# A change to a kernel

A Trainium2 kernel in Tile for eight cores. Each change is traced through the code before it is run; then its result is given, and at the end why.

## The reference

~~~python
import numpy as np
import jax
import jax.numpy as jnp
def _softmax(x, axis=-1):
    return jax.nn.softmax(x, axis=axis)
def _gelu(x):
    return jax.nn.gelu(x, approximate=True)
def _silu(x):
    return jax.nn.silu(x)
def _sigmoid(x):
    return jax.nn.sigmoid(x)
def _layernorm(x, axis=-1, eps=1e-05):
    m = jnp.mean(x, axis=axis, keepdims=True)
    v = jnp.var(x, axis=axis, keepdims=True)
    return (x - m) / jnp.sqrt(v + eps)
def _scatter_add(tgt, idx, src, axis=0):
    return tgt.at[idx].add(src)
def _segment_sum(src, seg, n):
    return jax.ops.segment_sum(src, seg, n)
kernel_name = 'mk_xattn_ffn_d1_seqx_r8_2c07eb'
def setup_float32(seed: int=0):
    np.random.seed(seed)
    _w = jnp.asarray
    def _rec_inputs():
        import jax
        import jax.numpy as jnp
        _rk = jax.random.key(0)
        x = 7.22e-05 + 1 * jax.random.normal(jax.random.fold_in(_rk, 1), (16, 56, 256), jnp.float32)
        _lenS = 56 - jax.random.randint(jax.random.fold_in(_rk, 7), (16,), 0, max(1, 56 // 4) + 1, jnp.int32)
        _lenS2 = 1500 - jax.random.randint(jax.random.fold_in(_rk, 8), (16,), 0, max(1, 1500 // 4) + 1, jnp.int32)
        _ctx_512P = jax.random.normal(jax.random.fold_in(_rk, 11), (16, 16, 64), jnp.float32)
        _ctx_512c = jax.random.dirichlet(jax.random.fold_in(_rk, 511), 0.3 * jnp.ones((16,), jnp.float32), (16, 1500))
        _ctx_512t = jnp.einsum('bsk,bkd->bsd', _ctx_512c, _ctx_512P)
        _ctx_512t = _ctx_512t * jax.lax.rsqrt(jnp.mean(jnp.square(_ctx_512t)) + 1e-12) * 0.953939
        ctx_512 = -0.000514642 + 1.00011 * (_ctx_512t + 0.3 * jax.random.normal(jax.random.fold_in(_rk, 611), (16, 1500, 64), jnp.float32))
        return (x, ctx_512)
    x, ctx_512 = _rec_inputs()
    def _L0_xattn_setup():
        import jax, jax.numpy as jnp
        import numpy as np
        B, S, H, NH, L = (2, 256, 256, 16, 64)
        HD = H // NH
        key = jax.random.key(0)
        k1, k2, k3, k4, k5 = jax.random.split(key, 5)
        scale = 0.02
        return {'q': jax.random.normal(k1, (B, S, H), dtype=jnp.float32), 'latent_kv': jax.random.normal(k2, (B, S, L), dtype=jnp.float32), 'Wq': jax.random.normal(k3, (H, H), dtype=jnp.float32) * scale, 'Wkv_expand': jax.random.normal(k4, (2 * H, L), dtype=jnp.float32) * scale, 'Wout': jax.random.normal(k5, (H, H), dtype=jnp.float32) * scale}
    _L0_xattn_all = _L0_xattn_setup()
    _L0_xattn_in = {k: v for k, v in _L0_xattn_all.items() if k in ('Wq', 'Wkv_expand', 'Wout')}
    del _L0_xattn_all
    def _L0_ffn_setup():
        import jax, jax.numpy as jnp
        import numpy as np
        EPS = 1e-05
        def _quant_weight(w):
            scale = jnp.mean(jnp.abs(w)) + EPS
            wq = jnp.clip(jnp.round(w / scale), -1.0, 1.0)
            return (wq, scale)
        def _quant_act(x):
            s = jnp.max(jnp.abs(x), axis=-1, keepdims=True) / 127.0 + EPS
            xq = jnp.clip(jnp.round(x / s), -128.0, 127.0)
            return (xq, s)
        def _qlinear(x, w):
            wq, ws = _quant_weight(w)
            xq, xs = _quant_act(x)
            y = jnp.einsum('bsi,oi->bso', xq, wq)
            return y * xs * ws
        key = jax.random.key(0)
        k1, k2, k3, k4 = jax.random.split(key, 4)
        H, I = (256, 1024)
        x = jax.random.normal(k1, (4, 512, H), dtype=jnp.float32)
        w_gate = jax.random.normal(k2, (I, H), dtype=jnp.float32) * (1.0 / np.sqrt(H))
        w_up = jax.random.normal(k3, (I, H), dtype=jnp.float32) * (1.0 / np.sqrt(H))
        w_down = jax.random.normal(k4, (H, I), dtype=jnp.float32) * (1.0 / np.sqrt(I))
        return {'x': x, 'w_gate': w_gate, 'w_up': w_up, 'w_down': w_down}
    _L0_ffn_all = _L0_ffn_setup()
    _L0_ffn_in = {k: v for k, v in _L0_ffn_all.items() if k in ('w_gate', 'w_up', 'w_down')}
    del _L0_ffn_all
    return {'x': x, 'ctx_512': ctx_512, 'L0_xattn_Wq': _L0_xattn_in['Wq'], 'L0_xattn_Wkv_expand': _L0_xattn_in['Wkv_expand'], 'L0_xattn_Wout': _L0_xattn_in['Wout'], 'L0_ffn_w_gate': _L0_ffn_in['w_gate'], 'L0_ffn_w_up': _L0_ffn_in['w_up'], 'L0_ffn_w_down': _L0_ffn_in['w_down']}
def reference_float32(x, ctx_512, L0_xattn_Wq, L0_xattn_Wkv_expand, L0_xattn_Wout, L0_ffn_w_gate, L0_ffn_w_up, L0_ffn_w_down):
    import jax
    import jax.numpy as jnp
    def _L0_xattn_ref(q, latent_kv, Wq, Wkv_expand, Wout):
        import jax, jax.numpy as jnp
        import numpy as np
        B, S, H, NH, L = (2, 256, 256, 16, 64)
        HD = H // NH
        b, sq, _ = q.shape
        sk = latent_kv.shape[1]
        qp = q @ Wq.T
        kv = latent_kv @ Wkv_expand.T
        k, v = jnp.split(kv, 2, axis=-1)
        qh = qp.reshape(b, sq, NH, HD).transpose(0, 2, 1, 3)
        kh = k.reshape(b, sk, NH, HD).transpose(0, 2, 1, 3)
        vh = v.reshape(b, sk, NH, HD).transpose(0, 2, 1, 3)
        inv_sqrt_d = 1.0 / jnp.sqrt(jnp.float32(HD))
        scores = jnp.einsum('bhqd,bhkd->bhqk', qh, kh) * inv_sqrt_d
        causal = jnp.tril(jnp.ones((sq, sk), dtype=bool))
        scores = jnp.where(causal, scores, jnp.finfo(scores.dtype).min)
        attn = jax.nn.softmax(scores, axis=-1)
        out = jnp.einsum('bhqk,bhkd->bhqd', attn, vh)
        out = out.transpose(0, 2, 1, 3).reshape(b, sq, H)
        return out @ Wout.T
    def _L0_ffn_ref(x, w_gate, w_up, w_down):
        import jax, jax.numpy as jnp
        import numpy as np
        EPS = 1e-05
        def _quant_weight(w):
            scale = jnp.mean(jnp.abs(w)) + EPS
            wq = jnp.clip(jnp.round(w / scale), -1.0, 1.0)
            return (wq, scale)
        def _quant_act(x):
            s = jnp.max(jnp.abs(x), axis=-1, keepdims=True) / 127.0 + EPS
            xq = jnp.clip(jnp.round(x / s), -128.0, 127.0)
            return (xq, s)
        def _qlinear(x, w):
            wq, ws = _quant_weight(w)
            xq, xs = _quant_act(x)
            y = jnp.einsum('bsi,oi->bso', xq, wq)
            return y * xs * ws
        gate = jax.nn.silu(_qlinear(x, w_gate))
        up = _qlinear(x, w_up)
        return _qlinear(gate * up, w_down)
    x = x + _L0_xattn_ref(_layernorm(x, axis=-1), ctx_512, L0_xattn_Wq, L0_xattn_Wkv_expand, L0_xattn_Wout)
    x = x + _L0_ffn_ref(_layernorm(x, axis=-1), L0_ffn_w_gate, L0_ffn_w_up, L0_ffn_w_down)
    return x
_drawn_inputs = setup_float32
def setup_float32(seed=0):
    import zlib
    import numpy as np
    out = dict(_drawn_inputs(seed))
    spreads = {}
    factors = {'L0_xattn_Wq': 62.609}
    for name, (base, spread) in spreads.items():
        noise = np.random.default_rng([zlib.crc32(name.encode()), seed]).standard_normal(out[name].shape)
        drawn = base * np.exp(spread * noise) if base else spread * noise
        out[name] = jnp.asarray(drawn.astype(out[name].dtype))
    for name, factor in factors.items():
        out[name] = (out[name] * factor).astype(out[name].dtype)
    return out
def setup_inputs():
    return {k: jnp.asarray(v).astype(jnp.bfloat16) for k, v in setup_float32(0).items()}
def reference(**inputs):
    out = reference_float32(**{k: v.astype(jnp.float32) for k, v in inputs.items()})
    return jax.tree.map(lambda v: v.astype(jnp.bfloat16), out)
~~~

## The kernel

This version passes the check below.

~~~python
import numpy as np
import ml_dtypes
from concourse import mybir
import concourse.bass as bass
import concourse.tile as tile
BF = mybir.dt.bfloat16
F32 = mybir.dt.float32
F16 = mybir.dt.float16
ALU = mybir.AluOpType
ACTF = mybir.ActivationFunctionType
AX = mybir.AxisListType
EPS = 1e-5
NEG = -1.0e30
R16 = 1536.0
RBF = 192.0
C_ID = 0
C_MASK = C_ID + 128
C_HB = C_MASK + 56
C_VB = C_HB + 2
C_EP = C_VB + 2
C_N = 256
def _consts():
    bf = ml_dtypes.bfloat16
    c = np.zeros((128, C_N), np.float32)
    c[:, C_ID:C_ID + 128] = np.eye(128)
    for b in range(2):
        for q in range(56):
            c[64 * b + q, C_MASK + q + 1:C_MASK + 56] = NEG
    p = np.arange(128)
    for h in range(2):
        c[:, C_HB + h] = (p % 32) // 16 == h
    for hh in range(2):
        c[:, C_VB + hh] = p // 64 == hh
    rest = 16.0 * np.sqrt(EPS)
    for r in range(3):
        part = float(np.float32(rest).astype(bf))
        c[r, C_EP] = part
        rest -= part
    return c.astype(bf)
def input_shard_spec():
    c = ("core_a", "core_b", "hbm")
    return {"x": (c, None, None), "ctx_512": (c, None, None),
            "L0_ffn_w_gate": (c, None), "L0_ffn_w_up": (c, None), "L0_ffn_w_down": (None, c)}
def kernel(tc, ins, outs):
    nc = tc.nc
    table = nc.inline_tensor(_consts())
    E = mybir.EngineType
    with (
        tc.sbuf_pool(name="sb", bufs=1) as sb,
        tc.tile_pool(name="psum", bufs=1, space=bass.MemoryType.PSUM) as psum,
        tc.manual_schedule(engines={E.PE, E.DVE, E.Activation, E.Pool}),
    ):
        _Kernel(tc, nc, ins, outs[0], table, sb, psum).run()
class _Kernel:
    def __init__(self, tc, nc, ins, out, table, sb, psum):
        self.tc, self.nc, self.ins, self.out, self.table = tc, nc, ins, out, table
        self.sb, self.psum = sb, psum
        self.n = 0
    def S(self, shape, dt, name=None):
        self.n += 1
        return self.sb.tile(shape, dt, name=name or f"t{self.n}")
    def P(self, bank, dt=F32):
        self.n += 1
        return self.psum.tile([128, 512 if dt == F32 else 1024], dt, name=f"p{bank}_{self.n}", tag=f"bank{bank}")
    def run(self):
        tc, nc, ins, S, P = self.tc, self.nc, self.ins, self.S, self.P
        x, ctx = ins["x"], ins["ctx_512"]
        wq_d, wkv_d, wo_d = ins["L0_xattn_Wq"], ins["L0_xattn_Wkv_expand"], ins["L0_xattn_Wout"]
        wg_d, wu_d, wd_d = ins["L0_ffn_w_gate"], ins["L0_ffn_w_up"], ins["L0_ffn_w_down"]
        cst = S([128, C_N], BF, "cst")
        xp = S([112, 256], BF, "xp")
        cx = S([56, 2, 64], BF, "cx")
        wq = S([128, 2, 256], BF, "wq")
        wkv = S([128, 4, 64], BF, "wkv")
        wo = S([128, 2, 256], BF, "wo")
        wsh = [S([128, 256], BF, f"wsh{i}") for i in range(3)]
        nc.sync.dma_start(out=xp[:], in_=x.rearrange("b s f -> (b s) f"))
        nc.scalar.dma_start(out=cst[:], in_=self.table[:, :])
        nc.sync.dma_start(out=wkv[:], in_=wkv_d.rearrange("(p a) i -> p a i", a=4))
        nc.sync.dma_start(out=wq[:], in_=wq_d.rearrange("(a p) i -> p a i", p=128))
        nc.gpsimd.dma_start(out=cx[:], in_=ctx[:, 0:56, :].rearrange("b k l -> k b l"))
        nc.gpsimd.dma_start(out=wsh[0][:], in_=wg_d[:, :])
        nc.gpsimd.dma_start(out=wsh[1][:], in_=wu_d[:, :])
        nc.gpsimd.dma_start(out=wsh[2][:].rearrange("p (a i) -> p a i", a=2), in_=wd_d.rearrange("(p a) i -> p a i", a=2))
        nc.gpsimd.dma_start(out=wo[:], in_=wo_d.rearrange("(a p) i -> p a i", p=128))
        self.loaded = (cst, xp, cx, wq, wkv, wo, wsh)
        every = [S([128, 8, 256], BF, f"every{c}") for c in range(4)]
        sums = S([128, 9, 3], F32, "sums")
        wall = [S([128, 8, 256], BF, f"wall{i}") for i in range(3)]
        self.shared = (*every, sums, *wall)
        with tc.collective(replica_groups=[list(range(8))], sems=8,
                           shared_outs=[*(t[:] for t in every + wall), sums[:, 0:8]]) as cl:
            self.body(cl)
    def body(self, cl):
        tc, nc, S, P = self.tc, self.nc, self.S, self.P
        cst, xp, cx, wq, wkv, wo, wsh = self.loaded
        every, (sums, *wall) = self.shared[0:4], self.shared[4:]
        ident = cst[:, C_ID:C_ID + 128]
        i112 = ident[0:112, 0:112]
        wz = S([128, 512], BF, "wz")
        nc.vector.memset(wz[:], 0.0)
        ctxT = S([64, 2, 2, 64], BF, "ctxT")
        nc.vector.memset(ctxT[:], 0.0)
        ones = S([128, 128], BF, "ones")
        nc.vector.memset(ones[:], 1.0)
        shf = S([112, 128], F32, "shf")
        nc.vector.memset(shf[:], 0.0)
        onesf = S([128, 128], F32, "onesf")
        nc.vector.memset(onesf[:], 1.0 / 262144.0)
        nc.vector.memset(sums[:, 8, :], EPS * 2048.0)
        neg = S([128, 128], BF, "neg")
        nc.vector.memset(neg[:], -R16)
        xrT = S([128, 2, 2, 64], BF, "xrT")
        nc.vector.memset(xrT[:], 0.0)
        vb = S([128, 2, 8, 34], BF, "vb")
        nc.vector.memset(vb[:], 0.0)
        e = S([128, 16, 64], BF, "e")
        nc.vector.memset(e[:, :, 56:64], 0.0)
        ct = S([128, 2, 258], BF, "ct")
        nc.vector.memset(ct[:, :, 0:256], -1.0 / 256.0)
        nc.vector.memset(ct[:, :, 256:257], 0.0)
        nc.vector.memset(ct[:, :, 257:258], 1.0 / 256.0)
        half = S([128, 1], F32, "half")
        nc.gpsimd.memset(half[:], -0.5)
        bneg = S([128, 1], F32, "bneg")
        nc.gpsimd.memset(bneg[:], -RBF)
        bpos = S([128, 1], F32, "bpos")
        nc.gpsimd.memset(bpos[:], R16)
        for b in range(2):
            nc.gpsimd.tensor_copy(out=shf[:, 64 * b:64 * b + 56], in_=cst[0:112, C_ID + 56 * b:C_ID + 56 * b + 56])
        sc = [P(g) for g in range(3)]
        def busy(t, count, n=512):
            for _ in range(count):
                nc.tensor.matmul(t[:, 0:n], lhsT=wz[:, 0:128], rhs=wz[:, 0:n], start=True, stop=True, skip_group_check=True)
        busy(sc[0], 5), busy(sc[0], 1, 128)
        st = S([112, 6], F32)
        nc.vector.bn_stats(out=st[:], in_=xp[:])
        mv = S([112, 2], F32)
        nc.vector.bn_aggr(out=mv[:], in_=st[:])
        xc = S([112, 256], BF, "xc")
        nc.vector.tensor_scalar(out=xc[:], in0=xp[:], scalar1=mv[:, 0:1], scalar2=None, op0=ALU.subtract)
        vr = S([112, 1], F32)
        nc.gpsimd.tensor_scalar(out=vr[:], in0=mv[:, 1:2], scalar1=16.0, scalar2=16.0 * EPS, op0=ALU.mult, op1=ALU.add)
        rs0 = S([112, 1], F32)
        nc.gpsimd.tensor_tensor(out=rs0[:], in0=vr[:], in1=half[0:112, :], op=ALU.pow)
        for k in range(2):
            nc.gpsimd.tensor_scalar(out=ct[:, k, k * 128:(k + 1) * 128], in0=ident, scalar1=1.0, scalar2=-1.0 / 256.0,
                                    op0=ALU.mult, op1=ALU.add)
        nc.gpsimd.tensor_copy(out=vb[:, :, :, 32:34].rearrange("p b h t -> p (b h) t"),
                              in_=cst[:, None, C_VB:C_VB + 2].to_broadcast([128, 16, 2]))
        idf = S([128, 128], F16, "idf")
        nc.gpsimd.tensor_copy(out=idf[:], in_=ident)
        asum = S([128, 3], F32, "asum")
        junk = S([128, 256], BF, "junk")
        xT = S([128, 2, 112], BF, "xT")
        wkT = S([64, 2, 128], BF, "wkT")
        wvT = S([64, 4, 64], BF, "wvT")
        wqT = S([128, 2, 2, 128], BF, "wqT")
        kTm = S([128, 2, 2, 112], BF, "kTm")
        qT = S([128, 2, 112], BF, "qT")
        rs1 = S([128, 1], F32, "rs1")
        woT = S([128, 2, 258], BF, "woT")
        nmax = S([128, 4, 4], BF, "nmax")
        tot = S([128, 3], F32, "tot")
        ws = S([128, 3], F32, "ws")
        wi = S([128, 3], F32, "wi")
        eT = S([128, 4, 2, 128], BF, "eT")
        wr = [S([128, 256], BF, f"wr{i}") for i in range(3)]
        wt = [S([128, 256], BF, f"wt{i}") for i in range(3)]
        oN = [S([128, 8, 16], BF, f"oN{gg}") for gg in range(2)]
        oT = [S([128, 128], BF, f"oT{gg}") for gg in range(2)]
        rS = [S([128, 4, 2], F32, f"rS{gg}") for gg in range(2)]
        mask_b = cst[:, None, C_MASK:C_MASK + 56].to_broadcast([128, 4, 56])
        t_ = {}
        def s3(g):
            return sc[g][:, 0:224].rearrange("p (h k) -> p h k", h=4)
        def abs_sum(i):
            nc.scalar.activation(out=junk[:], in_=wsh[i][:], func=ACTF.Abs, accum_out=asum[:, i:i + 1])
        def send_sums():
            inc = cl.remote_dma_broadcast_einops(sums[:, 0:8], asum[:], remote_sem=cl.sems[0], repeat="R p f -> S p R f")
            cl.wait_inc(cl.sems[0], inc, acquire=[sums[:, 0:8]])
        def cx_T():
            t_["cx"] = p = P(4, BF)
            for b in range(2):
                nc.tensor.transpose(p[0:64, b * 64:b * 64 + 56], cx[:, b, :], ident[0:56, 0:56])
        def cx_copy():
            nc.scalar.copy(out=ctxT[:, :, :, 0:56],
                           in_=t_["cx"][0:64, 0:128].rearrange("p (b k) -> p b k", b=2)[:, :, None, 0:56].to_broadcast([64, 2, 2, 56]))
        def kv_T(v):
            t_["kv", v] = p = P(6, BF)
            for a in range(4):
                nc.tensor.transpose(p[0:64, a * 64:(a + 1) * 64], wkv[64 * v:64 * v + 64, a, :], ident[64 * v:64 * v + 64, 64 * v:64 * v + 64])
        def wk_copy(o):
            nc.vector.tensor_copy(out=wkT[:, o].rearrange("l (g p a) -> l a g p", g=4, a=4),
                                  in_=t_["kv", 0][0:64, 0:256].rearrange("l (a g o p) -> l o a g p", a=4, g=4, o=2)[:, o])
        def wv_copy():
            nc.scalar.copy(out=wvT[:], in_=t_["kv", 1][0:64, 0:256].rearrange("l (a p) -> l a p", a=4))
        def x_T():
            t_["x"] = p = P(5, BF)
            for k in range(2):
                nc.tensor.transpose(p[:, k * 112:(k + 1) * 112], xc[:, k * 128:(k + 1) * 128], i112)
        def x_copy():
            nc.scalar.copy(out=xT[:], in_=t_["x"][:, 0:224].rearrange("p (a b) -> p a b", a=2))
        def wq_T(k):
            t_["wq", k] = p = P((7, 3)[k], BF)
            for a in range(2):
                nc.tensor.transpose(p[:, a * 128:(a + 1) * 128], wq[:, a, k * 128:(k + 1) * 128], ident)
        def wq_copy(k):
            nc.vector.tensor_copy(out=wqT[:, k].rearrange("l o (g r) -> l o g r", g=4),
                                  in_=t_["wq", k][:, 0:256].rearrange("l (g o r) -> l o g r", g=4, o=2))
        def k_mm():
            t_["k"] = p = P(4)
            for o in range(2):
                nc.tensor.matmul(p[:, o * 112:(o + 1) * 112].rearrange("p (b k) -> p b k", b=2),
                                 lhsT=wkT[:, o], rhs=ctxT[:, :, 0, 0:56], start=True, stop=True)
        def k_mask(o):
            nc.vector.tensor_tensor(out=kTm[:, o], in0=t_["k"][:, None, o * 112:(o + 1) * 112].to_broadcast([128, 2, 112]),
                                    in1=cst[:, C_HB:C_HB + 2, None].to_broadcast([128, 2, 112]), op=ALU.mult)
        def mask_mm(g):
            if g == 3:
                sc.append(P(3))
            nc.tensor.matmul(s3(g), lhsT=ident, rhs=mask_b, start=True, stop=False, skip_group_check=True)
        def q_mm():
            t_["q"] = p = P(5)
            for o in range(2):
                for k in range(2):
                    nc.tensor.matmul(p[:, o * 112:(o + 1) * 112], lhsT=wqT[:, k, o], rhs=xT[:, k, :],
                                     start=(k == 0), stop=(k == 1))
        def q_copy():
            nc.scalar.copy(out=qT[:], in_=t_["q"][:, 0:224].rearrange("p (a b) -> p a b", a=2))
        def rs_mm():
            t_["rs"] = p = P(5)
            nc.tensor.matmul(p[:, 0:1], lhsT=shf[:], rhs=rs0[:], start=True, stop=True)
        def rs_copy():
            nc.vector.tensor_copy(out=rs1[:], in_=t_["rs"][:, 0:1])
        def qk():
            for g in range(4):
                for o in range(2):
                    for b in range(2):
                        nc.tensor.matmul(s3(g)[64 * b:64 * b + 56, 2 * o:2 * o + 2, :],
                                         lhsT=qT[32 * g:32 * g + 32, o, 56 * b:56 * b + 56],
                                         rhs=kTm[32 * g:32 * g + 32, o, :, 56 * b:56 * b + 56],
                                         start=False, stop=False, skip_group_check=True, tile_position=(32 * g, 64 * b))
        def row_max(g):
            nc.vector.tensor_reduce(out=nmax[:, g, :], in_=s3(g), axis=AX.X, op=ALU.max, negate=True)
        def max_mm(g):
            nc.tensor.matmul(s3(g), lhsT=ident, rhs=nmax[:, g, :, None].to_broadcast([128, 4, 56]),
                             start=False, stop=True, skip_group_check=True)
        def exp(g):
            nc.scalar.activation(out=e[:, 4 * g:4 * g + 4, 0:56], in_=s3(g), func=ACTF.Exp, scale=rs1[:])
        def v_mm(b):
            if b == 0:
                t_["v"] = P(7)
            nc.tensor.matmul(t_["v"][:, b * 256:(b + 1) * 256].rearrange("m (p a) -> m p a", a=4),
                             lhsT=ctxT[:, b].rearrange("p a b -> p (a b)"),
                             rhs=wvT[:].rearrange("l a p -> l p a"), start=True, stop=True)
        def v_copy(t):
            nc.vector.tensor_copy(
                out=vb[64 * t:64 * t + 64, :, :, 16 * t:16 * t + 16].rearrange("p b h d -> p (b h) d"),
                in_=t_["v"][64 * t:64 * t + 64, :].rearrange("p (g t d) -> p g t d", t=2, d=16)[:, :, t, :])
        def xr_T():
            t_["xr"] = p = P(6, BF)
            for a in range(2):
                nc.tensor.transpose(p[:, a * 112:(a + 1) * 112], xp[:, a * 128:(a + 1) * 128], i112)
        def xr_copy():
            nc.scalar.copy(out=xrT[:, :, :, 0:56].rearrange("p a b k -> p (a b) k"),
                           in_=t_["xr"][:, 0:224].rearrange("p (a b) -> p a b", a=4))
        def wo_mm(k):
            t_["wo", k] = p = P(4 + k)
            for a in range(2):
                nc.tensor.matmul(p[:, 0:258], lhsT=wo[:, a, k * 128:(k + 1) * 128],
                                 rhs=ct[:, a, :], start=(a == 0), stop=(a == 1))
        def wo_copy(k):
            nc.scalar.copy(out=woT[:, k, :], in_=t_["wo", k][:, 0:258])
        def res_init(d):
            t_["px", d] = px = P(4 + d)
            for k in range(2):
                nc.tensor.matmul(px[:, 0:258], lhsT=xrT[:, k].rearrange("p a b -> p (a b)"), rhs=ct[:, k, :],
                                 start=(k == 0), stop=False, skip_group_check=True)
            nc.tensor.matmul(px[:, 256:257], lhsT=ones[:], rhs=cst[:, C_EP:C_EP + 1], start=False, stop=False, skip_group_check=True)
        def res_add(gg, d):
            nc.tensor.matmul(t_["px", d][:, 0:258], lhsT=oT[gg][:], rhs=woT[:, gg, :], start=False, stop=(gg == 1),
                             skip_group_check=True)
        def w_tot():
            nc.vector.tensor_reduce(out=tot[:], in_=sums[:].rearrange("p r f -> p f r"), axis=AX.X, op=ALU.add)
        def w_mean_mm():
            t_["sw"] = p = P(1)
            nc.tensor.matmul(p[:, 0:3], lhsT=onesf[:], rhs=tot[:], start=True, stop=True)
        def w_scale():
            nc.vector.tensor_copy(out=ws[:], in_=t_["sw"][:, 0:3])
        def w_inv():
            nc.vector.reciprocal(out=wi[:], in_=t_["sw"][:, 0:3])
        def w_round(i, eng):
            eng.tensor_scalar(out=wr[i][:], in0=wsh[i][:], scalar1=wi[:, i:i + 1], scalar2=RBF, op0=ALU.mult, op1=ALU.add)
        def w_T(i):
            if i != 1:
                t_["w", i] = P(i, BF)
            p = t_["w", i - i % 2]
            for k in range(2):
                nc.tensor.transpose(p[:, (i % 2) * 256 + k * 128:(i % 2) * 256 + (k + 1) * 128], wr[i][:, k * 128:(k + 1) * 128], ident)
        def w_sign(i):
            if i == 2:
                o = wt[i][:].rearrange("l (p a) -> l a p", a=2)
                p = t_["w", 2][:, 0:256].rearrange("l (a p) -> l a p", a=2)
            else:
                o = wt[i][:].rearrange("l (a p) -> l a p", p=64)
                p = t_["w", 0][:, 0:512].rearrange("l (a c p) -> l a c p", c=2, p=64)[:, :, i, :]
            nc.scalar.activation(out=o, in_=p, func=ACTF.Sign, bias=bneg[:])
        def w_send(i):
            inc = cl.remote_dma_broadcast_einops(wall[i][:], wt[i][:], remote_sem=cl.sems[1 + i], repeat="R p f -> S p R f")
            cl.wait_inc(cl.sems[1 + i], inc, acquire=[wall[i][:]])
        def e_T(g, bank):
            t_["e", g] = p = P(bank, BF)
            for o in range(2):
                nc.tensor.transpose(p[:, o * 128:(o + 1) * 128],
                                    e[:, 4 * g + 2 * o:4 * g + 2 * o + 2, :].rearrange("p a b -> p (a b)"), ident)
        def e_copy(g):
            nc.vector.tensor_copy(out=eT[:, g], in_=t_["e", g][:, 0:256].rearrange("p (a b) -> p a b", a=2))
        def e_T2():
            t_["e", 0] = p = P(6, BF)
            for g in range(2):
                for o in range(2):
                    nc.tensor.transpose(p[:, (2 * g + o) * 128:(2 * g + o + 1) * 128],
                                        e[:, 4 * g + 2 * o:4 * g + 2 * o + 2, :].rearrange("p a b -> p (a b)"), ident)
        def e_copy2():
            nc.vector.tensor_copy(out=eT[:, 0:2].rearrange("p a b c -> p (a b) c"),
                                  in_=t_["e", 0][:, 0:512].rearrange("p (a b) -> p a b", a=4))
        def av(gg):
            p = P(6 + gg)
            t_["av", gg] = po3 = p[:, 0:136].rearrange("p (h t) -> p h t", h=4)
            for j in range(2):
                for o in range(2):
                    g = 2 * gg + j
                    for b in range(2):
                        nc.tensor.matmul(po3[64 * b:64 * b + 64, j * 2 + o, :], lhsT=eT[:, g, o, 64 * b:64 * b + 64],
                                         rhs=vb[:, b, 2 * g + o, :], start=True, stop=True, skip_group_check=True)
        def av_inv(gg):
            nc.vector.reciprocal(out=rS[gg][:], in_=t_["av", gg][:, :, 32:34])
        def av_norm(gg):
            nc.vector.tensor_tensor(out=oN[gg][:].rearrange("p (h t) d -> p h t d", h=4),
                                    in0=t_["av", gg][:, :, 0:32].rearrange("p h (t d) -> p h t d", t=2),
                                    in1=rS[gg][:, :, :, None].to_broadcast([128, 4, 2, 16]), op=ALU.mult)
        def o_T(gg):
            t_["o", gg] = p = P(6 + gg, BF)
            nc.tensor.transpose(p[:, 0:128], oN[gg][:].rearrange("p h d -> p (h d)"), ident)
        def o_copy(gg):
            nc.vector.tensor_copy(out=oT[gg][:], in_=t_["o", gg][:, 0:128])
        sq = S([128, 257], BF, "sq")
        v2 = S([128, 1], F32)
        sde = S([128, 1], F32)
        def square():
            nc.scalar.activation(out=sq[:], in_=t_["px", 1][:, 0:257], func=ACTF.Square, scale=1.0 / 16.0, accum_out=v2[:])
            nc.scalar.activation(out=sde[:], in_=v2[:], func=ACTF.Sqrt, scale=EPS * EPS)
        def load_table(func):
            nc.scalar.activation(out=S([128, 1], F32)[:], in_=ones[:, 0:1], func=func)
        cx_T(), cx_copy(), kv_T(0), x_T()
        wk_copy(0), wk_copy(1), x_copy()
        wq_T(0), wq_copy(0), wq_T(1), wq_copy(1)
        abs_sum(0), abs_sum(2)
        k_mm()
        mask_mm(0)
        k_mask(0), k_mask(1)
        q_mm(), q_copy()
        mask_mm(1), mask_mm(2), mask_mm(3)
        kv_T(1), wv_copy()
        abs_sum(1), send_sums()
        qk()
        rs_mm()
        xr_T(), xr_copy()
        v_mm(0), v_mm(1)
        row_max(0), rs_copy(), max_mm(0)
        row_max(1), max_mm(1)
        wo_mm(0)
        row_max(2), max_mm(2)
        wo_mm(1)
        row_max(3), max_mm(3)
        for g in range(4):
            exp(g)
        wo_copy(0), wo_copy(1)
        load_table(ACTF.Sqrt)
        v_copy(0), w_tot(), v_copy(1)
        e_T2(), e_copy2()
        w_mean_mm(), w_inv()
        e_T(2, 7), e_copy(2)
        e_T(3, 2), e_copy(3)
        for i in range(3):
            w_round(i, nc.gpsimd)
        av(0), av_inv(0), w_scale(), av_norm(0)
        res_init(0)
        av(1), av_inv(1)
        w_T(0), w_T(1), w_sign(0), w_send(0), w_sign(1), w_send(1)
        o_T(0), av_norm(1), o_copy(0)
        res_init(1)
        o_T(1), o_copy(1)
        res_add(0, 1), res_add(0, 0)
        res_add(1, 1), res_add(1, 0)
        w_T(2)
        square()
        load_table(ACTF.Silu)
        w_sign(2), w_send(2)
        pxd, pxa = t_["px", 0], t_["px", 1]
        pxq = [P(6), P(7)]
        for k in range(2):
            nc.tensor.matmul(pxq[k][:, 0:128], lhsT=ones[0:1, :], rhs=neg[0:1, :], start=True, stop=False, skip_group_check=True)
        busy(P(3), 2)
        mx = S([128, 1], F32)
        nc.vector.tensor_reduce(out=mx[:], in_=pxd[:, 0:256], axis=AX.X, op=ALU.max, apply_absolute_value=True)
        dd = S([128, 1], F32)
        nc.vector.tensor_scalar(out=dd[:], in0=mx[:], scalar1=1.0 / 127.0, scalar2=sde[:], op0=ALU.mult, op1=ALU.add)
        rc = S([128, 1], F32)
        nc.vector.reciprocal(out=rc[:], in_=dd[:])
        ist = S([128, 1], F32)
        nc.vector.reciprocal(out=ist[:], in_=sde[:])
        xqT = S([128, 2, 128], BF, "xqT")
        xq = [S([128, 128], F16, f"xq{k}") for k in range(2)]
        nc.vector.tensor_scalar(out=xq[0][:], in0=pxd[:, 0:128], scalar1=rc[:], scalar2=R16, op0=ALU.mult, op1=ALU.add)
        nc.vector.tensor_scalar(out=xq[1][:], in0=pxd[:, 128:256], scalar1=rc[:], scalar2=R16, op0=ALU.mult, op1=ALU.add)
        sx = S([128, 1], F32)
        nc.vector.tensor_scalar(out=sx[:], in0=ist[:], scalar1=EPS, scalar2=dd[:], op0=ALU.mult, op1=ALU.mult)
        for k in range(2):
            nc.tensor.matmul(pxq[k][:, 0:128], lhsT=xq[k][:], rhs=idf[:], start=False, stop=True, skip_group_check=True)
            nc.vector.tensor_scalar(out=xqT[:, k, :], in0=pxq[k][:, 0:128], scalar1=-128.0, scalar2=127.0,
                                    op0=ALU.max, op1=ALU.min)
        sgu = S([128, 2], F32)
        nc.vector.tensor_scalar(out=sgu[:], in0=ws[:, 0:2], scalar1=sx[:], scalar2=None, op0=ALU.mult)
        esu = S([128, 1], F32)
        nc.vector.reciprocal(out=esu[:], in_=sgu[:, 1:2])
        nc.vector.tensor_scalar(out=esu[:], in0=esu[:], scalar1=EPS, scalar2=None, op0=ALU.mult)
        sud = S([128, 1], F32)
        nc.vector.tensor_tensor(out=sud[:], in0=sgu[:, 1:2], in1=ws[:, 2:3], op=ALU.mult)
        h = S([128, 8, 2, 64], BF, "h")
        sl = S([128, 8, 2, 64], F32, "sl")
        mm = S([128, 2], F32)
        for n, (c, r0, r1) in enumerate(((0, 0, 4), (0, 4, 8), (1, 0, 8))):
            cols = (r1 - r0) * 64
            G, U = [P(bank)[:, 0:cols].rearrange("p (a b) -> p a b", b=64) for bank in ((3, 1), (0, 2), (6, 7))[n]]
            for i, B in ((0, G), (1, U)):
                for k in range(2):
                    nc.tensor.matmul(B, lhsT=xqT[:, k, :],
                                     rhs=wall[c][:].rearrange("p r (i k b) -> p i k r b", i=2, k=2)[:, i, k, r0:r1],
                                     start=(k == 0), stop=(k == 1), skip_group_check=True)
            nc.scalar.activation(out=sl[:, r0:r1, c, :], in_=G, func=ACTF.Silu, scale=sgu[:, 0:1])
            nc.vector.tensor_tensor(out=h[:, r0:r1, c, :], in0=sl[:, r0:r1, c, :], in1=U, op=ALU.mult)
            if r1 == 8:
                nc.vector.tensor_reduce(out=mm[:, c:c + 1], in_=h[:, :, c, :], axis=AX.XY, op=ALU.max, apply_absolute_value=True)
        m1 = S([128, 1], F32)
        nc.scalar.copy(out=m1[:], in_=pxa[:, 257:258])
        x1 = S([128, 256], F32, "x1")
        nc.scalar.activation(out=x1[:], in_=pxa[:, 0:256], func=ACTF.Identity, bias=m1[:])
        py = [P(4), P(5)]
        for c in range(2):
            for k in range(8):
                nc.tensor.matmul(py[c][:, 0:128], lhsT=neg[:], rhs=wall[2][:, k, c * 128:(c + 1) * 128],
                                 start=(k == 0), stop=False, skip_group_check=True)
        busy(P(3), 2)
        ma = S([128, 1], F32)
        nc.vector.tensor_tensor(out=ma[:], in0=mm[:, 0:1], in1=mm[:, 1:2], op=ALU.max)
        dh = S([128, 1], F32)
        nc.vector.tensor_scalar(out=dh[:], in0=ma[:], scalar1=1.0 / 127.0, scalar2=esu[:], op0=ALU.mult, op1=ALU.add)
        rh = S([128, 1], F32)
        nc.vector.reciprocal(out=rh[:], in_=dh[:])
        hq = S([128, 1024], F16, "hq")
        hf = h[:].rearrange("p r c b -> p (r c b)")
        nc.scalar.activation(out=hq[:, 512:1024], in_=hf[:, 512:1024], func=ACTF.Identity, scale=rh[:], bias=bpos[:])
        hqT = S([128, 8, 128], F16, "hqT")
        phs = []
        for c in range(4):
            if c < 2:
                nc.vector.tensor_scalar(out=hq[:, c * 256:(c + 1) * 256], in0=hf[:, c * 256:(c + 1) * 256],
                                        scalar1=rh[:], scalar2=R16, op0=ALU.mult, op1=ALU.add)
            ph = P((6, 7, 0, 2)[c], F16)
            phs.append(ph)
            for j in range(2):
                nc.tensor.transpose(ph[:, j * 128:(j + 1) * 128], hq[:, (2 * c + j) * 128:(2 * c + j + 1) * 128], idf[:])
        for c in range(4):
            nc.vector.tensor_scalar(out=hqT[:, c * 2:c * 2 + 2, :], in0=phs[c][:, 0:256].rearrange("p (a b) -> p a b", a=2),
                                    scalar1=R16 - 128.0, scalar2=R16 + 127.0, op0=ALU.max, op1=ALU.min)
            for d in range(2):
                for k in range(c * 2, c * 2 + 2):
                    nc.tensor.matmul(py[d][:, 0:128], lhsT=hqT[:, k, :], rhs=wall[2][:, k, d * 128:(d + 1) * 128],
                                     start=False, stop=(k == 7), skip_group_check=True)
        fs = S([128, 1], F32)
        nc.vector.tensor_tensor(out=fs[:], in0=dh[:], in1=sud[:], op=ALU.mult)
        mine = S([128, 256], BF, "mine")
        for c in range(2):
            cols = slice(c * 128, (c + 1) * 128)
            nc.vector.scalar_tensor_tensor(out=mine[:, cols], in0=py[c][:, 0:128], scalar=fs[:], in1=x1[:, cols], op0=ALU.mult, op1=ALU.add)
        out_dmas = []
        ov = self.out.rearrange("(r b) s f -> b s r f", b=2)
        for i in range(4):
            b, s0 = i // 2, 28 * (i % 2)
            p0 = 64 * b + s0
            rows = every[i][p0:p0 + 28]
            inc = cl.remote_dma_broadcast_einops(rows, mine[p0:p0 + 28, :], remote_sem=cl.sems[4 + i], repeat="R p f -> S p R f")
            cl.wait_inc(cl.sems[4 + i], inc, acquire=[rows])
            out_dmas.append((nc.sync if i % 2 == 0 else nc.scalar, ov[b][s0:s0 + 28], rows))
        for eng, o, rows in out_dmas:
            eng.dma_start(out=o, in_=rows)
~~~

## The check

Each version is built for the chip and then run in the instruction-level simulator with its race detector on. The run must end, and the outputs must be finite and agree with the reference within bounds. A version can fail by a data race, a semaphore race, a deadlock, NaN or inf, wrong values, a read of memory that it has not written, or a refusal by the build. The simulator fills memory that was never written with NaN and refuses most reads of bytes that still belong to an earlier tile. Tile gives a tile its slot at its first write; tiles of one tag take their slots in the order in which the code first writes them, while other ready work may be reordered; a deadlock over slots is found when the kernel is built.

## Change 1, to the kernel above

~~~diff
--- before.py
+++ after.py
@@ -99,7 +99,7 @@
         i112 = ident[0:112, 0:112]
         wz = S([128, 512], BF, "wz")
         nc.vector.memset(wz[:], 0.0)
-        ctxT = S([64, 2, 2, 64], BF, "ctxT")
+        ctxT = S([128, 2, 2, 64], BF, "ctxT")
         nc.vector.memset(ctxT[:], 0.0)
         ones = S([128, 128], BF, "ones")
         nc.vector.memset(ones[:], 1.0)
@@ -110,12 +110,8 @@
         nc.vector.memset(sums[:, 8, :], EPS * 2048.0)
         neg = S([128, 128], BF, "neg")
         nc.vector.memset(neg[:], -R16)
-        xrT = S([128, 2, 2, 64], BF, "xrT")
-        nc.vector.memset(xrT[:], 0.0)
-        vb = S([128, 2, 8, 34], BF, "vb")
-        nc.vector.memset(vb[:], 0.0)
-        e = S([128, 16, 64], BF, "e")
-        nc.vector.memset(e[:, :, 56:64], 0.0)
+        wkT = S([128, 2, 128], BF, "wkT")
+        nc.vector.memset(wkT[64:128], 0.0)
         ct = S([128, 2, 258], BF, "ct")
         nc.vector.memset(ct[:, :, 0:256], -1.0 / 256.0)
         nc.vector.memset(ct[:, :, 256:257], 0.0)
@@ -139,6 +135,10 @@
         nc.vector.bn_aggr(out=mv[:], in_=st[:])
         xc = S([112, 256], BF, "xc")
         nc.vector.tensor_scalar(out=xc[:], in0=xp[:], scalar1=mv[:, 0:1], scalar2=None, op0=ALU.subtract)
+        xrT = S([128, 2, 2, 64], BF, "xrT")
+        vb = S([128, 2, 8, 34], BF, "vb")
+        e = S([128, 16, 64], BF, "e")
+        wvT = S([128, 4, 64], BF, "wvT")
         vr = S([112, 1], F32)
         nc.gpsimd.tensor_scalar(out=vr[:], in0=mv[:, 1:2], scalar1=16.0, scalar2=16.0 * EPS, op0=ALU.mult, op1=ALU.add)
         rs0 = S([112, 1], F32)
@@ -146,15 +146,11 @@
         for k in range(2):
             nc.gpsimd.tensor_scalar(out=ct[:, k, k * 128:(k + 1) * 128], in0=ident, scalar1=1.0, scalar2=-1.0 / 256.0,
                                     op0=ALU.mult, op1=ALU.add)
-        nc.gpsimd.tensor_copy(out=vb[:, :, :, 32:34].rearrange("p b h t -> p (b h) t"),
-                              in_=cst[:, None, C_VB:C_VB + 2].to_broadcast([128, 16, 2]))
         idf = S([128, 128], F16, "idf")
         nc.gpsimd.tensor_copy(out=idf[:], in_=ident)
         asum = S([128, 3], F32, "asum")
         junk = S([128, 256], BF, "junk")
         xT = S([128, 2, 112], BF, "xT")
-        wkT = S([64, 2, 128], BF, "wkT")
-        wvT = S([64, 4, 64], BF, "wvT")
         wqT = S([128, 2, 2, 128], BF, "wqT")
         kTm = S([128, 2, 2, 112], BF, "kTm")
         qT = S([128, 2, 112], BF, "qT")
@@ -184,17 +180,17 @@
             for b in range(2):
                 nc.tensor.transpose(p[0:64, b * 64:b * 64 + 56], cx[:, b, :], ident[0:56, 0:56])
         def cx_copy():
-            nc.scalar.copy(out=ctxT[:, :, :, 0:56],
+            nc.scalar.copy(out=ctxT[0:64, :, :, 0:56],
                            in_=t_["cx"][0:64, 0:128].rearrange("p (b k) -> p b k", b=2)[:, :, None, 0:56].to_broadcast([64, 2, 2, 56]))
         def kv_T(v):
             t_["kv", v] = p = P(6, BF)
             for a in range(4):
                 nc.tensor.transpose(p[0:64, a * 64:(a + 1) * 64], wkv[64 * v:64 * v + 64, a, :], ident[64 * v:64 * v + 64, 64 * v:64 * v + 64])
         def wk_copy(o):
-            nc.vector.tensor_copy(out=wkT[:, o].rearrange("l (g p a) -> l a g p", g=4, a=4),
+            nc.vector.tensor_copy(out=wkT[0:64, o].rearrange("l (g p a) -> l a g p", g=4, a=4),
                                   in_=t_["kv", 0][0:64, 0:256].rearrange("l (a g o p) -> l o a g p", a=4, g=4, o=2)[:, o])
         def wv_copy():
-            nc.scalar.copy(out=wvT[:], in_=t_["kv", 1][0:64, 0:256].rearrange("l (a p) -> l a p", a=4))
+            nc.scalar.copy(out=wvT[0:64], in_=t_["kv", 1][0:64, 0:256].rearrange("l (a p) -> l a p", a=4))
         def x_T():
             t_["x"] = p = P(5, BF)
             for k in range(2):
@@ -220,12 +216,12 @@
             if g == 3:
                 sc.append(P(3))
             nc.tensor.matmul(s3(g), lhsT=ident, rhs=mask_b, start=True, stop=False, skip_group_check=True)
-        def q_mm():
-            t_["q"] = p = P(5)
+        def q_mm(k):
+            if k == 0:
+                t_["q"] = P(5)
             for o in range(2):
-                for k in range(2):
-                    nc.tensor.matmul(p[:, o * 112:(o + 1) * 112], lhsT=wqT[:, k, o], rhs=xT[:, k, :],
-                                     start=(k == 0), stop=(k == 1))
+                nc.tensor.matmul(t_["q"][:, o * 112:(o + 1) * 112], lhsT=wqT[:, k, o], rhs=xT[:, k, :],
+                                 start=(k == 0 and o == 0), stop=(k == 1), skip_group_check=True)
         def q_copy():
             nc.scalar.copy(out=qT[:], in_=t_["q"][:, 0:224].rearrange("p (a b) -> p a b", a=2))
         def rs_mm():
@@ -284,7 +280,7 @@
         def w_tot():
             nc.vector.tensor_reduce(out=tot[:], in_=sums[:].rearrange("p r f -> p f r"), axis=AX.X, op=ALU.add)
         def w_mean_mm():
-            t_["sw"] = p = P(1)
+            t_["sw"] = p = P(6)
             nc.tensor.matmul(p[:, 0:3], lhsT=onesf[:], rhs=tot[:], start=True, stop=True)
         def w_scale():
             nc.vector.tensor_copy(out=ws[:], in_=t_["sw"][:, 0:3])
@@ -317,7 +313,7 @@
         def e_copy(g):
             nc.vector.tensor_copy(out=eT[:, g], in_=t_["e", g][:, 0:256].rearrange("p (a b) -> p a b", a=2))
         def e_T2():
-            t_["e", 0] = p = P(6, BF)
+            t_["e", 0] = p = P(0, BF)
             for g in range(2):
                 for o in range(2):
                     nc.tensor.transpose(p[:, (2 * g + o) * 128:(2 * g + o + 1) * 128],
@@ -351,41 +347,48 @@
         def square():
             nc.scalar.activation(out=sq[:], in_=t_["px", 1][:, 0:257], func=ACTF.Square, scale=1.0 / 16.0, accum_out=v2[:])
             nc.scalar.activation(out=sde[:], in_=v2[:], func=ACTF.Sqrt, scale=EPS * EPS)
+        def pads():
+            nc.vector.memset(wvT[64:128], 0.0)
+            nc.vector.memset(xrT[:], 0.0)
+            nc.vector.memset(vb[:], 0.0)
+            nc.vector.memset(e[:, :, 56:64], 0.0)
+            nc.gpsimd.tensor_copy(out=vb[:, :, :, 32:34].rearrange("p b h t -> p (b h) t"),
+                                  in_=cst[:, None, C_VB:C_VB + 2].to_broadcast([128, 16, 2]))
         def load_table(func):
             nc.scalar.activation(out=S([128, 1], F32)[:], in_=ones[:, 0:1], func=func)
         cx_T(), cx_copy(), kv_T(0), x_T()
         wk_copy(0), wk_copy(1), x_copy()
         wq_T(0), wq_copy(0), wq_T(1), wq_copy(1)
-        abs_sum(0), abs_sum(2)
         k_mm()
-        mask_mm(0)
-        k_mask(0), k_mask(1)
-        q_mm(), q_copy()
-        mask_mm(1), mask_mm(2), mask_mm(3)
-        kv_T(1), wv_copy()
-        abs_sum(1), send_sums()
+        k_mask(0), k_mask(1), pads()
+        abs_sum(0), abs_sum(1)
+        q_mm(0), q_mm(1), q_copy()
+        for g in range(4):
+            mask_mm(g)
+        kv_T(1)
+        abs_sum(2), send_sums()
+        wv_copy()
         qk()
         rs_mm()
-        xr_T(), xr_copy()
+        row_max(0), rs_copy(), max_mm(0)
         v_mm(0), v_mm(1)
-        row_max(0), rs_copy(), max_mm(0)
         row_max(1), max_mm(1)
+        xr_T()
+        row_max(2), max_mm(2)
         wo_mm(0)
-        row_max(2), max_mm(2)
+        row_max(3), max_mm(3)
         wo_mm(1)
-        row_max(3), max_mm(3)
         for g in range(4):
             exp(g)
-        wo_copy(0), wo_copy(1)
+        xr_copy(), wo_copy(0), wo_copy(1)
         load_table(ACTF.Sqrt)
-        v_copy(0), w_tot(), v_copy(1)
+        w_tot(), w_mean_mm(), v_copy(0), v_copy(1), w_inv(), w_scale()
         e_T2(), e_copy2()
-        w_mean_mm(), w_inv()
         e_T(2, 7), e_copy(2)
         e_T(3, 2), e_copy(3)
         for i in range(3):
             w_round(i, nc.gpsimd)
-        av(0), av_inv(0), w_scale(), av_norm(0)
+        av(0), av_inv(0), av_norm(0)
         res_init(0)
         av(1), av_inv(1)
         w_T(0), w_T(1), w_sign(0), w_send(0), w_sign(1), w_send(1)
@@ -434,11 +437,10 @@
         for n, (c, r0, r1) in enumerate(((0, 0, 4), (0, 4, 8), (1, 0, 8))):
             cols = (r1 - r0) * 64
             G, U = [P(bank)[:, 0:cols].rearrange("p (a b) -> p a b", b=64) for bank in ((3, 1), (0, 2), (6, 7))[n]]
-            for i, B in ((0, G), (1, U)):
-                for k in range(2):
-                    nc.tensor.matmul(B, lhsT=xqT[:, k, :],
-                                     rhs=wall[c][:].rearrange("p r (i k b) -> p i k r b", i=2, k=2)[:, i, k, r0:r1],
-                                     start=(k == 0), stop=(k == 1), skip_group_check=True)
+            for i, k in ((0, 0), (1, 0), (0, 1), (1, 1)) if n == 0 else ((0, 0), (0, 1), (1, 0), (1, 1)):
+                nc.tensor.matmul((G, U)[i], lhsT=xqT[:, k, :],
+                                 rhs=wall[c][:].rearrange("p r (i k b) -> p i k r b", i=2, k=2)[:, i, k, r0:r1],
+                                 start=(k == 0), stop=(k == 1), skip_group_check=True)
             nc.scalar.activation(out=sl[:, r0:r1, c, :], in_=G, func=ACTF.Silu, scale=sgu[:, 0:1])
             nc.vector.tensor_tensor(out=h[:, r0:r1, c, :], in0=sl[:, r0:r1, c, :], in1=U, op=ALU.mult)
             if r1 == 8:
@@ -461,11 +463,11 @@
         nc.vector.reciprocal(out=rh[:], in_=dh[:])
         hq = S([128, 1024], F16, "hq")
         hf = h[:].rearrange("p r c b -> p (r c b)")
-        nc.scalar.activation(out=hq[:, 512:1024], in_=hf[:, 512:1024], func=ACTF.Identity, scale=rh[:], bias=bpos[:])
+        nc.scalar.activation(out=hq[:, 768:1024], in_=hf[:, 768:1024], func=ACTF.Identity, scale=rh[:], bias=bpos[:])
         hqT = S([128, 8, 128], F16, "hqT")
         phs = []
         for c in range(4):
-            if c < 2:
+            if c < 3:
                 nc.vector.tensor_scalar(out=hq[:, c * 256:(c + 1) * 256], in0=hf[:, c * 256:(c + 1) * 256],
                                         scalar1=rh[:], scalar2=R16, op0=ALU.mult, op1=ALU.add)
             ph = P((6, 7, 0, 2)[c], F16)
~~~

### Trace

1. The diff in order.
 - `ctxT` grows from 64 to 128 partitions.
 - `wkT` is declared early with 128 partitions and `memset(wkT[64:128])`. The early memsets of `xrT`, `vb` and `e` go.
 - `xrT`, `vb`, `e` and a 128-partition `wvT` are declared after `xc`. The Pool copy into `vb[..., 32:34]` leaves its old place.
 - `cx_copy`, `wk_copy` and `wv_copy` write `[0:64]`.
 - `q_mm` takes `k`, with one start for two column ranges of bank 5.
 - `w_mean_mm` moves from bank 1 to 6, `e_T2` from bank 6 to 0.
 - `pads()` holds the moved memsets and the Pool copy.
 - The call list is reordered: `abs_sum`, `xr_T`, `xr_copy`, `v_mm`, `w_tot`, `w_mean_mm`, `w_inv`, `w_scale`.
 - The first gate/up pass interleaves G and U. `hq` is split 768/256 between DVE and ACT.

2. Contraction over 128 partitions. Are rows 64 to 127 written on both operands?
 - `k_mm` uses `lhsT=wkT[:, o]` and `rhs=ctxT[:, :, 0, 0:56]`. `memset(ctxT[:])` covers all 128 rows, and `memset(wkT[64:128])` covers the upper rows. `wk_copy(0)` and `wk_copy(1)` fill `[0:64]` for both o.
 - `v_mm` uses `ctxT[:, b]`, 128 by 128, and `wvT[:]`. The upper `wvT` rows come from `pads()`, the lower from `wv_copy`; both calls precede `v_mm(0)`.
 - The added products are 0 times 0. Output shapes are unchanged, since K is not an output dimension. The ranges start at partition 64 with 64 rows, so dim 0 still steps one row.
 - Wider partitions add no bytes per partition.

3. Moved memsets, each against its first other access.
 - `xrT`: memset in `pads()`, then `xr_copy` writes columns 0:56, then `res_init(0)` reads 64 columns. The pads 56:64 hold zero.
 - `vb`: memset, Pool copy of 32:34, then `v_copy(0)` and `v_copy(1)`; `av(0)` reads later. The Pool copy is issued after the memset in program order, so Tile sees the write-after-write across DVE and Pool.
 - `e`: `memset(e[:, :, 56:64])` stands before `exp(0)`, which writes 0:56; `e_T2` reads all 64.
 - `pads` is a closure called after all its tiles are bound, so every name resolves.

4. Can the Pool copy now stall Pool into a cycle? It waits for the DVE memset of `vb`, which follows `k_mask(1)`, which follows `k_mm` on PE. `k_mm` needs only `wkT` and `ctxT`. Pool work that others need early (`rs0`, `ct`, `shf`, `idf`) stands before the copy in Pool order. `w_round` comes after and needs `w_inv`. Nothing upstream of the memset waits on later Pool work.

5. `q_mm` flags. The sequence is:
 - k=0, o=0: start true, columns 0:112. The clear covers bank 5 on all four quadrants.
 - k=0, o=1: start false, columns 112:224. The bits there were just cleared, so it overwrites.
 - k=1, o=0 and o=1: start false, bits set, both accumulate.
 
 The Trainium skill's PSUM page gives this as a working idiom: `first_mm` only on the first matmul of the bank, with disjoint columns for the others. No other start falls inside, since PE runs `q_mm(0), q_mm(1)` back to back. `t_["q"]` is made once, at k=0.

6. Bank 5 order: x, q, rs, wo(1), px(1). Release of each: `x_copy`, `q_copy`, `rs_copy`, `wo_copy(1)`. Each is called before the next tile's first write: `x_copy()` before `q_mm(0)`, `q_copy()` before `rs_mm()`, `rs_copy()` before `wo_mm(1)`, and `wo_copy(1)` before `res_init(1)`.

7. Bank 6 order: kv 0, kv 1, xr, sw, av(0), o(0), pxq[0]. Does the later `xr_copy` trap `w_mean_mm`?
 - ACT runs `exp(0..3)`, then `xr_copy`. `w_mean_mm` waits for `xr_copy`, which waits for the four exps, which wait for `max_mm(3)`, already earlier on PE. DVE's `row_max(3)` precedes `w_tot`. No arrow returns to `w_mean_mm`.
 - `xr_T` waits for `wv_copy`, which ACT runs after `abs_sum(2)`; it needs only `kv_T(1)`.
 - sw is read by `w_inv` and `w_scale`, both called before `av(0)` takes the bank. The old late `w_scale` call is gone, so no read of sw is called after `av(0)`.

8. Bank 0: sc[0], e 0, w 0, then U of pass 1 (`(0, 2)` gives G bank 0). `e_T2` waits for `exp(0)`, the last reader of sc[0]. `w_T(0)` waits for `e_copy2`, earlier on DVE than anything needing `w_T(0)`. The label just given is off: in pass 1 bank 0 is G and bank 2 is U; the order stands. Bank 1: sc[1], then U of pass 0, with nothing between now.

9. Banks 7, 3 and 4. Bank 7: wq 0, v, e 2, av(1); `v_copy(1)` is called before `e_T(2, 7)`. Bank 3: wq 1, sc[3] at `mask_mm(3)`, after `wq_copy(1)`. Bank 4: cx, k, wo 0, px 0; `k_mask(1)` precedes `wo_mm(0)`, and `wo_copy(0)` precedes `res_init(0)`.

10. Collective sums. `asum` columns are written by `abs_sum(0)`, `abs_sum(1)`, `abs_sum(2)`, all before `send_sums()`. DVE now meets `w_tot` before `v_copy(0)`, so it can sit waiting for other cores. Those cores send after ACT work that needs PE and DVE only up to `q_copy`, never another core's data. `cl.sems[0]` has the same single send and wait; indices 1 to 7 are untouched.

11. `qk` and the max chain: `mask_mm(g)` starts bank g for all g before `qk()`. `row_max(g)` still precedes `max_mm(g)`, and that precedes `exp(g)`. `v_mm`, `xr_T` and `wo_mm` slipped between write banks 7, 6, 4 and 5, so their clears miss banks 0 to 3. `rs1` is written by `rs_copy` before `exp(0)`.

12. Interleaved pass 0: G bank 3 start, U bank 1 start, G add, U add. Separate 2 KiB banks, so neither start clears the other's bits. Passes 1 and 2 keep the old order.

13. `hq`: DVE writes 0:256, 256:512 and 512:768 for c = 0, 1, 2; ACT writes 768:1024. Together 1024 columns, each written before its transposes at c. Both compute h times rh plus 1536 into fp16, as the two halves did.

14. Weighing. No uncovered byte, lost bit or slot cycle appears. The riskiest new access is `w_mean_mm` on bank 6 between xr and av(0); it is closed by `xr_copy()` called ahead of it and `w_inv(), w_scale()` ahead of `av(0)`. The shared start in `q_mm` is next, closed by `start=(k == 0 and o == 0)` over disjoint columns. The version is expected to pass.

Verdict before the run: it passes the check (chance of passing: 90 in 100).

### Result

The version passed the check.

## Why change 1 passed

A near version gave wrong values:

~~~text
AssertionError: relative error 2.113238e-02 > 2e-2
assert 0.021132375444891906 < 0.02
~~~

From that version to this one (the hunks that bear on the fault; 7 others are left out):

~~~diff
--- before.py
+++ after.py
@@ -228,5 +222,5 @@
             for o in range(2):
                 nc.tensor.matmul(t_["q"][:, o * 112:(o + 1) * 112], lhsT=wqT[:, k, o], rhs=xT[:, k, :],
-                                 start=(k == 0), stop=(k == 1), skip_group_check=True)
+                                 start=(k == 0 and o == 0), stop=(k == 1), skip_group_check=True)
         def q_copy():
             nc.scalar.copy(out=qT[:], in_=t_["q"][:, 0:224].rearrange("p (a b) -> p a b", a=2))
~~~

The easiest break was `q_mm`. Two accumulation groups stay open at once in bank 5: columns 0:112 (o=0) and 112:224 (o=1), with the k loop now outermost. The rule, from the Trainium skill's PSUM page: a `first_mm` matmul clears the written bits of the whole 2 KiB bank on the quadrants it writes, not only of its own columns, and no error is raised.

`start=(k == 0 and o == 0)` keeps it right. One start clears the bank; the k=0, o=1 matmul finds clear bits and overwrites; both k=1 matmuls find set bits and add.

The near version had `start=(k == 0)`. Its k=0, o=1 start cleared the bits of columns 0:112, so the k=1, o=0 matmul overwrote: that half of q kept only input features 128 to 255. q stayed finite, scores for half the heads were wrong, and the message is a value error, 2.113238e-02 against 2e-2. The small excess fits an attention term added to a much larger `x` (likely; not run separately). The other seven hunks are not printed; the fault as traced here needs none of them.

On a chip. No chip run of this version is shown, and a pass in the simulator leaves that open.

The trace in hindsight. Step 5 decided it: it ran the four matmuls of `q_mm` and found the single start sufficient, which is exactly what the near version lacked. Step 8 holds one false phrase, "then U of pass 1": bank 0 serves G there, since `(0, 2)` is the (G, U) pair; the same step corrects it, and the bank order sc[0], e 0, w 0, G is unaffected. Recounting the rest (banks 3 to 7, the 768 + 256 columns of `hq`, the padded rows) finds nothing else false. The bank lists of steps 6 to 9 are incomplete, though: they leave out bank 2 and later tiles such as `py` in banks 4 and 5, whose order the diff does not change. Step 14 ranked the bank 6 move of `w_mean_mm` above the shared start; the near run shows the start to be the sharper risk. The passing run settles, for the build and the simulator, the doubts over cycles of waits in steps 4, 7 and 10.

To carry over. When an accumulation loop is turned so that several column groups on the same quadrants of one PSUM bank are open together, check that only the first matmul issued there carries the start flag and that the groups use disjoint columns.
